# A change to a kernel

A Trainium2 kernel in raw Bass. Each change is traced through the code before it is run; then its result is given, and at the end why.

## The inputs

From the reference program:

~~~python
kernel_name = 'mk_recurrent_d1_jaxref_r8_3ea9d3'
~~~

The reference program's inputs, by name, type and shape:

~~~text
L0_attn_x: float32 [4, 512, 128]
L0_attn_Wq: float32 [8, 128, 128]
L0_attn_Wk: float32 [8, 128, 128]
L0_attn_Wv: float32 [8, 128, 128]
L0_ffn_ln_g: float32 [128]
L0_ffn_ln_b: float32 [128]
L0_ffn_w_qkv: float32 [3072, 128]
L0_ffn_w_lo: float32 [128, 1024]
L0_ffn_rt_q: float32 [2, 128]
L0_ffn_rt_kv: float32 [2, 128]
L0_ffn_qnorm_g: float32 [2, 128]
L0_ffn_cnorm_g: float32 [2, 128]
L0_ffn_null_kv: float32 [2, 2, 16, 1, 64]
L0_ffn_w_q: float32 [2, 1024, 128]
L0_ffn_w_kv: float32 [2, 2048, 128]
L0_ffn_w_out: float32 [2, 128, 1024]
~~~

## The kernel

This version passes the check below. Parts that the changes do not touch are left out, as marked.

~~~python
from contextlib import ExitStack
import numpy as np
import concourse.bass as bass
from concourse import mybir
P = 128
B, N, D = 4, 512, 128
BLK = N // P
NB = B * BLK
HA = 8
DH = 64
H = 16
PAIRS = H // 2
# ... lines 13 to 16 left out
G = 2
# ... lines 18 to 30 left out
SCALE = DH**-0.5
# ... lines 32 to 41 left out
def shape_constants():
    f = np.float32
    c = {}
    c["ident"] = np.eye(P, dtype=f)
# ... lines 46 to 85 left out
CONSTS = ["ident", "causal", "cos", "sin", "window", "rmask", "rinvk", "half", "eps", "iota", "base", "own", "fold"]
def build(nc, dram, out):
    ctx = ExitStack()
    with ctx:
# ... lines 90 to 99 left out
        ident = sb("ident", [P, P])
# ... lines 101 to 105 left out
        windowf = sb("windowf", [P, BLK * P])
        windowb = sb("windowb", [P, BLK * P], BF16)
        windowx = sb("windowx", [P, BLK * P], BF16)
        rmask = sb("rmask", [P, CTX])
        rinvk = sb("rinvk", [P, 1])
        half = sb("half", [P, 3])
        eps = sb("eps", [P, 2, NITER])
        iota = sb("iota", [P, CTX])
        base = sb("base", [P, 1])
        own = sb("own", [P, H])
        fold = sb("fold", [P, NQ])
        lng = sb("lng", [P, 1])
        lnb = sb("lnb", [P, 1])
        qg = sb("qg", [P, G])
        nkv = sb("nkv", [P, 2, G, PAIRS])
        cg = sb("cg", [P, G])
        cgs = sb("cgs", [P, G])
        rtq = sb("rtq", [P, G])
        rtk = sb("rtk", [P, G])
        NK = sb("NK", [P, G, H])
        NKT = sb("NKT", [H, G, D])
        NV = sb("NV", [H, G, D])
        gscr = sb("gscr", [P, D])
        RS = sb("RS", [P, CTX])
        RU = sb("RU", [P, CTX])
        RE = sb("RE", [P, CTX])
        rsmax = sb("rsmax", [P, 1])
        rm = sb("rm", [P, 1])
        rna = sb("rna", [P, 1])
        rsum = sb("rsum", [P, 1])
        rln = sb("rln", [P, 1])
        rm8 = sb("rm8", [P, 8])
        qhalf = sb("qhalf", [P, P])
        chosen = sb("chosen", [P, KV_ROWS], mybir.dt.uint32)
        xrows = nc.dram_tensor("xrows", (B * N, D), F32, kind="Internal").ap()
        qrow_t = sb("qrow_t", [P, Q_ROWS])
        qcode = sb("qcode", [P, BLK, G * B])
        rcount = sb("rcount", [P, BLK, G * B])
        rcnt = sb("rcnt", [P, BLK, B])
        EARLY = 14848
        early = sb("early", [P, EARLY])
        STAGE = 13824
        stage = sb("stage", [P, STAGE])
        def part(region, at, shape):
            size = int(np.prod(shape))
            names = "abcdef"[:len(shape)]
            v = region[:, at:at + size]
            if len(shape) == 1:
                return v, at + size
            spec = f"p ({' '.join(names)}) -> p {' '.join(names)}"
            return v.rearrange(spec, **{n: s for n, s in zip(names, shape)}), at + size
        o = 0
        xnT, o = part(early, o, [B, N])
        xlnT, o = part(early, o, [B, N])
        wqk, o = part(early, o, [2, 2, PAIRS // 2, P])
        wv, o = part(early, o, [PAIRS, P])
        bo, o = part(early, o, [PAIRS, D])
        dead_in_b = o
        GA, o = part(early, o, [HA, D])
        wvT, o = part(early, o, [HA, D])
        after_b = o
        wqk_in, o = part(early, o, [PAIRS, 2, 2, 2, DH // 2])
        assert o <= EARLY, o
        o = 0
        xn = sT[:].rearrange("p b (k d) -> p (b k) d", d=D)
        xh2 = loc[:].rearrange("p b (k d) -> p (b k) d", d=D)
        bv, o = part(stage, o, [PAIRS, D])
        aq, o = part(stage, o, [HA, D])
        ak, o = part(stage, o, [HA, D])
        RT, o = part(stage, o, [B, RT_ROWS])
        o = 5120
        before_routed = o
        nkb, o = part(stage, o, [G, PAIRS, H])
        nvb, o = part(stage, o, [G, PAIRS, H])
        routed_weights = o
        cq, o = part(stage, o, [G * PAIRS, D])
        ck, o = part(stage, o, [G * PAIRS, D])
        cv, o = part(stage, o, [G * PAIRS, D])
        co, o = part(stage, o, [G * PAIRS, D])
        assert o <= STAGE, o
        stats = sb("stats", [P, NB, 6])
        mv = sb("mv", [P, NB, 2])
        var3 = sb("var3", [P, 3, NB])
        rs3 = sb("rs3", [P, 3, NB])
        tmp3 = sb("tmp3", [P, 3, NB])
        o = 0
        yT, o = part(stage, o, [2, N])
        vN, o = part(stage, o, [2, BLK, D])
        simA, o = part(stage, o, [2, 3, N])
        assert o <= before_routed, o
        end_of_a = o
        o = 0
        pB, o = part(stage, o, [2, NW, P])
        pTB, o = part(stage, o, [NW, P])
        vS, o = part(stage, o, [2, BLK, P])
        vB, o = part(stage, o, [2, BLK, P])
        assert o <= before_routed, o
        o = routed_weights
        rc, o = part(stage, o, [2, 2, N])
        rs, o = part(stage, o, [2, 2, N])
        end_of_rope = o - B * KV_SETS * D
        axB, o = part(stage, STAGE - 2 * N, [2, N])
        rot, o = part(early, 0, [2, 2, N])
        qkT, o = part(early, after_b, [2, 2, 2, N])
        assert o <= EARLY, o
        nmB = sb("nmB", [P, 2, NW])
        rsB = sb("rsB", [P, 2, NW])
        riB = sb("riB", [P, NW])
        o = 0
        qsel, o = part(early, o, [G, B, 2 * P])
        pC, o = part(early, o, [3, 4, P])
        U, o = part(early, o, [WQ, H, NQ])
        assert o <= dead_in_b - PAIRS * D, o
        OHQ, o = part(early, dead_in_b, [NB, P])
        assert o <= after_b, o
        axC, o = part(early, after_b, [H, WQ, NQ])
        pTC, o = part(early, o, [2, 4 * P])
        assert o <= EARLY, o
        o = 0
        oT, o = part(stage, o, [B, BLK, G, W])
        OHS, o = part(stage, o, [2, BLK, P])
        oN, o = part(stage, o, [2, BLK, D])
        sN, o = part(stage, o, [2, BLK, D])
        assert o <= routed_weights, o
        o = before_routed
        XT, o = part(stage, o, [2, P])
        XN, o = part(stage, o, [6, D])
        res, o = part(stage, o, [NB, D])
        XF, o = part(stage, end_of_rope, [G * B, KV_SETS, D])
        yN, o = part(stage, end_of_rope + G * B * KV_SETS * D, [2, BLK, D])
        assert o <= STAGE, o
        eN, _ = part(stage, end_of_rope + (G * B * KV_SETS - 2 * BLK) * D, [2, BLK, D])
        nsC = sb("nsC", [P, G, B, WQ + 1, 4])
        nmC = sb("nmC", [P, 3, 4])
        dnC = sb("dnC", [P, 3, 4])
# ... lines 241 to 246 left out
        ps = ctx.enter_context(nc.psum_tensor("ps", [P, 8, N], F32))
        s_x = [sem(f"s_x{b}") for b in range(B)]
        s_ident = sem("s_ident")
        s_const = sem("s_const")
# ... lines 251 to 254 left out
        s_wb = sem("s_wb")
        s_wv = sem("s_wv")
# ... lines 257 to 265 left out
        s_xh2 = sem("s_xh2")
# ... lines 267 to 269 left out
        prep_out = sem("prep_out")
        prep_in = sem("prep_in")
# ... lines 272 to 281 left out
        y_out = sem("y_out")
        y_in = sem("y_in")
# ... lines 284 to 307 left out
        ax_in = sem("ax_in")
        out_done = sem("out_done")
        loc_in = sem("loc_in")
        code_out = sem("code_out")
        qcode_in = sem("qcode_in")
        ohq_in = sem("ohq_in")
        qsel_out = sem("qsel_out")
        qsel_in = sem("qsel_in")
        oT_zero = sem("oT_zero")
        u_out = sem("u_out")
        u_act = sem("u_act")
        u_dve = sem("u_dve")
        null_out = sem("null_out")
        null_in = sem("null_in")
        s_rows = sem("s_rows")
        chosen_in = sem("chosen_in")
        gathered = [sem(f"gathered_{i}") for i in range(G * B)]
        xn_in = sem("xn_in")
        xt_out = sem("xt_out")
        xt_in = sem("xt_in")
        csim_out = sem("csim_out")
        cmax_in = sem("cmax_in")
        cexp_in = sem("cexp_in")
        cnorm_in = sem("cnorm_in")
        cpT_out = sem("cpT_out")
        cpT_in = sem("cpT_in")
        cax_out = sem("cax_out")
        cax_in = sem("cax_in")
        pn16_in = sem("pn16_in")
        pnT_out = sem("pnT_out")
        pnT_in = sem("pnT_in")
        cout_out = sem("cout_out")
        cout_in = sem("cout_in")
        ft_out = sem("ft_out")
        ft_in = sem("ft_in")
        fin_out = sem("fin_out")
        y_ready = sem("y_ready")
        ohq_scaled = sem("ohq_scaled")
        oN_half = sem("oN_half")
        rcnt_in = sem("rcnt_in")
        e_ready = sem("e_ready")
        res_in = sem("res_in")
        s_out = sem("s_out")
        N_CONST = 2 + 5 + 1
        N_LATE = len(CONSTS) - 1 - 5 + 3
        def at_least(eng, s, n):
            if not isinstance(n, int) or n > 0:
                eng.wait_ge(s, n)
        def sweep(eng, n, body):
            body(0, True, False)
            with eng.Fori(1, n - 1) as i:
                body(i, False, False)
            body(n - 1, False, True)
        def sequences(eng, body):
            body(0, 0, 0, None)
            for g in range(G):
                if g > 0:
                    body(g, 0, g * B, (g - 1, B - 1, g * B - 1))
                with eng.Fori(1, B) as b:
                    body(g, b, b + g * B, (g, b - 1, b + (g * B - 1)))
        LAST = (G - 1, B - 1, G * B - 1)
        A_STEPS = [[(m, m * P, m * P, (m + 1) * P) for m in range(BLK)],
                   [(0, 0, P, N), (2, 3 * P, 3 * P, N)],
# ... lines 371 to 376 stand in the diff
        PLACED = 2 * 2 * 16
        W2C_LATE = 8
        W2C_IN_A = 8 - W2C_LATE
        W_NULL, W_W2C = 2 * UNITS, 2 * UNITS + 1
        @block.sync
        def _(sp):
            xv = dram["x"].rearrange("b (k p) d -> p (b k) d", p=P)
            def load_x(b):
                sp.dma_start(x[:, b * BLK:(b + 1) * BLK, :], xv[:, b * BLK:(b + 1) * BLK, :]).then_inc(s_x[b], 16)
            def load_scores(half8):
                heads = slice(HA // 2 * half8, HA // 2 * (half8 + 1))
                sp.dma_start(aq[:, heads, :], dram["Wq"][heads].rearrange("h e d -> e h d")).then_inc(s_wa[half8], 16)
                sp.dma_start(ak[:, heads, :], dram["Wk"][heads].rearrange("h e d -> e h d")).then_inc(s_wa[half8], 16)
            for b in range(B):
                load_x(b)
            load_scores(0)
            load_scores(1)
            sp.dma_start(ident[:], dram["ident"]).then_inc(s_ident, 16)
            sp.dma_start(rtq[:], dram["rt_q"]).then_inc(s_rtw, 16)
            sp.dma_start(rtk[:], dram["rt_kv"]).then_inc(s_rtw, 16)
            sp.dma_start(bv, dram["bv"]).then_inc(s_wb, 16)
            sp.dma_start(wvT, dram["WvT"]).then_inc(s_wv, 16)
            sp.dma_start(lng[:], dram["ln_g"]).then_inc(s_const, 16)
            sp.dma_start(lnb[:], dram["ln_b"]).then_inc(s_const, 16)
            early_tiles = {"rmask": rmask, "causal": causal, "rinvk": rinvk, "half": half, "eps": eps}
            for name, t in early_tiles.items():
                sp.dma_start(t[:], dram[name]).then_inc(s_const, 16)
            sp.dma_start(cg[:], dram["cg"]).then_inc(s_const, 16)
            sp.dma_start(qg[:], dram["qg"]).then_inc(s_late, 16)
            sp.dma_start(nkv[:], dram["null"]).then_inc(s_late, 16)
            late_tiles = {"cos": cos, "sin": sin, "window": windowf, "iota": iota, "base": base, "own": own, "fold": fold}
            for name, t in late_tiles.items():
                sp.dma_start(t[:], dram[name]).then_inc(s_late, 16)
            sp.dma_start(bo, dram["bo"]).then_inc(s_late, 16)
            for t, name, landed in ((cq, "cq", s_wc), (ck, "ck", s_wc), (cv, "cv", s_wo), (co, "co", s_wo)):
                sp.dma_start(t, dram[name]).then_inc(landed, 16)
            sp.dma_start(wqk_in.rearrange("p a k h f d -> p a (k h f d)"), dram["wqk"]).then_inc(s_wqk, 16)
            sp.wait_ge(logits_in, 1)
            for w in range(WQ):
                sp.dma_start(RS[Q_AT + G * B * w:Q_AT + G * B * (w + 1), 0:W],
                             RU[Q_AT:Q_AT + G * B, W * w:W * (w + 1)]).then_inc(s_spread, 16)
            sp.wait_ge(s_xhat, B)
            sp.dma_start(xrows.rearrange("(c p) d -> p c d", p=P), xhat[:]).then_inc(s_rows, 16)
            def place(j, qk, a):
                sp.wait_ge(rot_in, 2 * (2 * j + qk + 1))
                for f in range(2):
                    for h in range(2):
                        at, to = W * a + DH // 2 * h, DH * h + DH // 2 * f
                        sp.dma_start(qkT[to:to + DH // 2, j % 2, qk, a, :],
                                     rot[at:at + DH // 2, qk, f, :]).then_inc(qk_placed[qk][a], 16)
            for j in range(NG):
                if j >= 2:
                    for h in range(2):
                        sp.wait_ge(sim_out[h], 4 * (j - 1))
                for qk, a in ((0, 0), (1, 0), (0, 1), (1, 1)) if j == 0 else ((0, 0), (0, 1), (1, 0), (1, 1)):
                    place(j, qk, a)
            ov = out.rearrange("b (k p) d -> p (b k) d", p=P)
            for b in range(B - 1):
                sp.wait_ge(res_in, b + 1)
                sp.dma_start(ov[:, b * BLK:(b + 1) * BLK, :], res[:, b * BLK:(b + 1) * BLK, :]).then_inc(s_out, 16)
            for hf in range(2):
                at = slice((B - 1) * BLK + 2 * hf, (B - 1) * BLK + 2 * hf + 2)
                sp.wait_ge(res_in, B + hf)
# ... lines 440 to 442 left out
        def _(pool):
# ... lines 444 to 448 left out
            pool.tensor_copy(identb[:], ident[:])
# ... lines 450 to 462 left out
            pool.wait_ge(prep_in, J_GA + 2)
# ... lines 464 to 480 left out
            for qk in range(2):
                for f in range(2):
                    to = wqk[:, qk, f].rearrange("p j (a h d) -> p (j a) h d", a=2, h=2)
                    t = pool.tensor_scalar(to, wqk_in[:, :, qk, :, f, :], (SCALE, 1.0)[qk], None, ALU.mult)
# ... lines 485 to 533 left out
                if u + 1 < NU:
                    shifted(u + 1)
                if u + 4 < NU:
                    add(u + 4)
                if u < B:
                    pick_columns(u)
                if u == B:
                    pool.wait_ge(chosen_in, 1)
                if B <= u < B + B * KV_SETS:
                    gather(0, (u - B) // KV_SETS, 1 + (u - B) % KV_SETS)
            pool.drain()
            def fetch(g, b, k):
                it = g * B + b
                at_least(pool, cax_out, (it - 1) * WQ + k + 2)
                pool.tensor_copy(XN[:, k, :], xhat[:, b * BLK, :] if k == 0 else
                                 XF[:, (1 - g) * B + b, k - 1, :]).then_inc(xn_in, 1)
            pool.wait_ge(roped, NU)
            for g in range(G):
                for b in range(B):
                    it = g * B + b
                    pool.wait_ge(gathered[it], 16 * KV_SETS)
                    for k in range(KV_SETS + 1):
                        fetch(g, b, k)
                        if 1 <= it <= B and k > 0:
                            gather(1, it - 1, k)
                    if it == 0:
                        pool.wait_ge(loc_in, B)
                        pool.memset(oT[:], 0.0).then_inc(oT_zero, 1)
                        pool.wait_ge(qsel_out, B)
                        for c in range(NB):
                            at = OHQ[:, c, :]
                            t = pool.tensor_scalar(at, at, rcnt[:, c % BLK, c // BLK:c // BLK + 1], None, ALU.mult)
                        t.then_inc(ohq_scaled, 1)
        @block.tensor
        def _(pe):
            def bank(i, n=1):
                return ps[:, i] if n == 1 else ps[:, i:i + n]
            def job(k):
                at_least(pe, prep_in, k - 3)
                return bank(4 + k % 4)
            def product(to, j, lhs, rhs):
                for k in range(4):
                    h = 8 * (j // 2) + 2 * k + j % 2
                    rows = slice(DH * (h % 2), DH * (h % 2 + 1))
                    t = pe.matmul(to[:, k * D:(k + 1) * D], lhs[rows, h // 2, :], rhs[rows, h // 2, :],
                                  start=True, stop=True)
                return t
            for j in range(2):
                pe.wait_ge(s_wa[j], 32)
                to = job(J_GA + j)
                for k in range(4):
                    t = pe.matmul(to[:, k * D:(k + 1) * D], aq[:, 4 * j + k, :], ak[:, 4 * j + k, :],
                                  start=True, stop=True)
                t.then_inc(prep_out, 1)
            pe.wait_ge(s_ident, 16)
            for b in range(B):
                to = job(J_XNT + b)
                pe.wait_ge(s_xn, b + 1)
                for k in range(BLK):
                    t = pe.transpose(to[:, k * P:(k + 1) * P], xn[:, b * BLK + k, :], ident[:])
                t.then_inc(prep_out, 1)
            pe.wait_ge(prep_in, J_XNT + B)
            pe.wait_ge(s_rt, 1)
# ... lines 597 to 617 stand in the diff
            clear_sums(0)
            def a_y(h, b, jobs=0):
                u = 4 * h + b
                pe.wait_ge(g_loaded, h + 1)
                at_least(pe, v_in, u)
                if jobs:
                    pe.wait_ge(w_in, min(jobs, W_W2C + W2C_IN_A))
                pe.matmul(bank(7), gscr[:], xnT[:, b, :], start=True, stop=True).then_inc(y_out, 1)
            def a_v(h, b):
                u = 4 * h + b
                pe.wait_ge(y_in, u + 1)
                for k in range(BLK):
                    t = pe.matmul(ps[:, 7, k * D:(k + 1) * D], xnT[:, b, k * P:(k + 1) * P],
                                  wvT[:, bass.ds(h, 1), :].rearrange("p o d -> p (o d)"), start=True, stop=True)
                t.then_inc(v_out, 1)
            def a_scores(h, b, s):
                u = 4 * h + b
                if s == 0:
                    pe.wait_ge(y_in, u + 1)
                if s == 0:
                    at_least(pe, diag_in, u)
                else:
                    at_least(pe, relu_in, 2 * u + s - 2)
                for m, at, q0, q1 in A_STEPS[s]:
                    t = pe.matmul(ps[:, 4 + s, at:at + q1 - q0], xnT[:, b, m * P:(m + 1) * P],
                                  yT[:, b % 2, q0:q1], start=True, stop=True)
                t.then_inc(sc_out, 1)
            def a_sums(h, b, s):
                u = 4 * h + b
                if s == 0:
                    pe.wait_ge(v_in, u + 1)
                    pe.wait_ge(diag_in, u + 1)
                else:
                    pe.wait_ge(relu_in, 2 * u + s)
                for m, at, q0, q1 in A_STEPS[s]:
                    t = pe.matmul(ps[:, b, q0:q1], vN[:, b % 2, m, :], simA[:, b % 2, s, at:at + q1 - q0],
                                  start=False, stop=False, skip_group_check=True)
                return t
            def weights(job, prior):
                pe.wait_ge(v_in, prior)
                at_least(pe, w_in, job)
                if job == W_NULL:
                    pe.wait_ge(s_wc, 32)
                    pe.wait_ge(s_wo, 32)
                    pe.wait_ge(s_null, 1)
                    for p in range(PAIRS):
                        for i, (null, w) in enumerate(((nkb, cq), (nkb, cq), (nvb, co), (nvb, co))):
                            g = i % G
                            t = pe.matmul(ps[NQ * i:NQ * i + H, 7, 0:P], null[:, g, p, :], w[:, g * PAIRS + p, :],
                                          start=(p == 0), stop=(p == PAIRS - 1))
                            if p == PAIRS - 1 and i < 3:
                                t.then_inc(nulls_out, 1)
                else:
                    t = product(bank(7), job - W_W2C, cv, co)
                t.then_inc(w_out, 1)
            def score_weights(job, prior):
                pe.wait_ge(v_in, prior)
                at_least(pe, w_in, job)
                if job == 0:
                    pe.wait_ge(s_wc, 32)
                for k in range(4):
                    for j, i in ((job, 7), (job + 1, 3)):
                        h = 8 * (j // 2) + 2 * k + j % 2
                        rows = slice(DH * (h % 2), DH * (h % 2 + 1))
                        t = pe.matmul(ps[:, i, k * D:(k + 1) * D], cq[rows, h // 2, :], ck[rows, h // 2, :],
                                      start=True, stop=True)
                        if k == 3:
                            t.then_inc(w_out, 1)
            def close(b):
                pe.matmul(bank(b), identb[:], zerob[:], start=False, stop=True).then_inc(pv_done, 1)
            def b_project(s):
                j, qk = divmod(s, 2)
                b, p = divmod(2 * j, PAIRS)
                if s > 0:
                    pe.wait_ge(roped, s)
# ... lines 693 to 700 stand in the diff
                    more = not (last and b == UNITS - 1)
                    at = W_W2C + 2 * b
                    jobs = (at, at + 1) if last and 2 * b < W2C_IN_A else ()
                    ready = (0, 4, 6, 8)[b] if first else 0
                    a_scores(h, b, 0)
                    if b > 0:
                        a_sums(h, b - 1, 2)
                    elif not first:
                        a_sums(h - 1, UNITS - 1, 2)
                    if last and b > 0:
                        close(b - 1)
                    if not more:
                        pe.wait_ge(s_wq, 1)
                        pe.wait_ge(sT_in, 2)
# ... lines 715 to 720 stand in the diff
                    if first and b == 1:
                        pe.wait_ge(logits_in, 1)
                    if first and b > 0:
                        clear_sums(b)
                    a_sums(h, b, 0)
                    if first:
                        if b == 0:
                            score_weights(0, prior=4 * h + b + 2)
                    elif jobs and more:
                        weights(jobs[0], prior=4 * h + b + 2)
                    elif more:
                        a_v(nh, nb)
                    a_scores(h, b, 2)
                    a_sums(h, b, 1)
                    if jobs and more:
                        weights(jobs[1], prior=4 * h + b + 2)
                    if first and b < UNITS - 1:
                        score_weights(2 * b + 2, prior=4 * h + b + 2)
                    if first and b == UNITS - 1:
                        weights(W_NULL, prior=4 * h + b + 2)
            sweep(pe, HA, head)
            b_project(1)
            a_sums(HA - 1, UNITS - 1, 2)
            close(UNITS - 1)
            def code_columns():
                pe.wait_ge(codes, 2)
                pe.wait_ge(w_in, W_NULL + 1)
                pe.transpose(ps[:, 4, 0:KV_ROWS], RE[0:KV_ROWS, 0:NKV], ident[0:KV_ROWS, 0:KV_ROWS])
                rows = slice(Q_AT, Q_AT + Q_ROWS)
                for g in range(G):
                    pe.transpose(ps[:, 5, W + g * H:W + (g + 1) * H], NKT[:, g, :], ident[0:H, 0:H])
                pe.transpose(ps[:, 5, 0:Q_ROWS], qhalf[rows, :], ident[rows, rows]).then_inc(code_out, 1)
            def b_values(u):
                b, p = divmod(u, PAIRS)
                if u == 0:
                    pe.wait_ge(sT_in, UNITS - 1)
                if u >= 2:
                    pe.wait_ge(pT_in, 2 * (u - 1))
                for k in range(BLK):
                    t = pe.matmul(ps[:, 2, k * P:(k + 1) * P], xlnT[:, b, k * P:(k + 1) * P],
                                  wv[:, p, :], start=True, stop=True)
                t.then_inc(vB_out, 1)
            def b_scores(u):
                if u > 0:
                    pe.wait_ge(exp_in, 2 * u)
                for h, odd in ((0, 0), (1, 1), (0, 1), (1, 0)):
                    rows = slice(DH * h, DH * (h + 1))
                    pe.matmul(ps[W * odd:W * (odd + 1), 4 + h, :], identb[rows, rows],
                              (windowb if odd == h else windowx)[rows, :], start=True, stop=True)
                j, a = divmod(u, 2)
                for qk in range(2):
                    pe.wait_ge(qk_placed[qk][a], PLACED * (j + 1))
                qT, flat = qkT[:, j % 2, 0, a, :], qkT[:, j % 2, 1, a, :]
                kT = flat.rearrange("p (r i t) -> p r i t", r=2, t=W)
                for i in range(BLK):
                    for h, odd in ((0, 0), (1, 1), (0, 1), (1, 0)):
                        rows = slice(DH * h, DH * (h + 1))
                        w = 2 * i + odd
                        if odd or i == 0:
                            keys = kT[rows, :, i, :]
                        else:
                            keys = flat[rows, W * i:W * (i + 4)].rearrange("p (c t) -> p c t", t=W)[:, 0:4:3, :]
# ... lines 783 to 787 left out
            def b_turn_probs(u):
# ... lines 789 to 791 left out
                for h in range(2):
                    pe.wait_ge(norm_in, 2 * u + h + 1)
                    for i in range(BLK):
                        t = pe.transpose(ps[:, 2 + h, i * P:(i + 1) * P], pB[:, u % 2, BLK * h + i, :], ident[:])
# ... lines 796 to 810 left out
            def b_out(u):
                b, p = divmod(u, PAIRS)
# ... lines 813 to 815 left out
                for k in range(BLK):
                    to = slice(k * P, (k + 1) * P)
                    t = pe.matmul(ps[:, 7, to], axB[:, u % 2, to], bo[:, p, :], start=(p == 0 and k == 0),
                                  stop=(p == PAIRS - 1), skip_group_check=True)
# ... lines 820 to 830 left out
            def late_weights(n):
                for j in (n, n + 1):
                    pe.wait_ge(w_in, W_W2C + max(j - 1, W2C_IN_A))
                    product(bank(6 + j % 2), j, cv, co).then_inc(w_out, 1)
# ... lines 835 to 867 left out
            def turn(it, k):
                at_least(pe, xt_in, it * 6 + k)
                at_least(pe, xn_in, it * 6 + k + 1)
                pe.transpose(ps[:, 4, 0:P], XN[:, k, :], ident[:]).then_inc(xt_out, 1)
# ... lines 872 to 905 left out
            def turn_probs(it, w):
                pe.wait_ge(cnorm_in, it * WQ + w + 1)
                at_least(pe, cpT_in, it * WQ + w)
                for hg in range(4):
                    t = pe.transpose(ps[:, 3, hg * P:(hg + 1) * P], pC[:, w % 3, hg, :], ident[:])
# ... lines 911 to 985 left out
            def turn_back(b, early=True, late=True):
                at_least(pe, ft_in, 3 * b)
                if early:
                    for j in range(BLK):
                        to = slice(j * P, (j + 1) * P)
                        t = pe.transpose(ps[:, 4, to], OHQ[:, b * BLK + j, :], ident[:])
                    t.then_inc(ft_out, 1)
                    for j in range(BLK):
                        to = slice(j * P, (j + 1) * P)
                        t = pe.transpose(ps[:, 7, to], sT[:, b, to], ident[:])
                    t.then_inc(ft_out, 1)
                if late:
                    for j in range(BLK):
                        to = slice(j * P, (j + 1) * P)
                        t = pe.transpose(ps[:, 6, to], oT[:, b, j].rearrange("p g s -> p (g s)"), ident[:])
                    t.then_inc(ft_out, 1)
            def spread(b):
                pe.wait_ge(ft_in, 3 * b + 3)
                at_least(pe, y_ready, b)
                for j in range(BLK):
                    t = pe.matmul(ps[:, 5, j * P:(j + 1) * P], OHS[:, b % 2, j, :], oN[:, b % 2, j, :], start=True, stop=True)
                t.then_inc(fin_out, 1)
            def last_turn(b):
                pe.wait_ge(ft_in, 3 * b + 2)
                for hf in range(2):
                    for j in range(2):
                        t = pe.transpose(ps[:, (6, 4)[hf], j * P:(j + 1) * P],
                                         oT[:, b, 2 * hf + j].rearrange("p g s -> p (g s)"), ident[:])
                    t.then_inc(ft_out, 1)
            def last_spread(b):
                pe.wait_ge(y_ready, b)
                for hf in range(2):
                    pe.wait_ge((ft_in, oN_half)[hf], (3 * b + 3, 1)[hf])
                    for j in range(2):
                        t = pe.matmul(ps[:, (5, 3)[hf], j * P:(j + 1) * P], OHS[:, b % 2, 2 * hf + j, :],
                                      oN[:, b % 2, 2 * hf + j, :], start=True, stop=True)
                    t.then_inc(fin_out, 1)
            g, _, it = LAST
            turn_probs(it, 5)
            pe.wait_ge(ohq_scaled, 1)
            turn_back(0)
            mix(it, 4)
            turn_probs(it, 6)
            spread(0)
            mix(it, 5)
            null_probs(it)
            turn_back(1)
            mix(it, 6)
            spread(1)
            turn_back(2)
            project(g, it, 0)
            spread(2)
            turn_back(3, late=False)
            project(g, it, 1)
            pe.wait_ge(cout_in, G * B)
            last_turn(3)
            last_spread(3)
        @block.scalar
        def _(act):
            act.preload_act_table_set("natural_log_exp_and_others")
            act.wait_ge(s_var, 1)
            act.activation(tmp3[:, 0, :], var3[:, 0, :], ACT.Ln)
            act.drain()
# ... lines 1049 to 1055 stand in the diff
                                   ACT.Copy).then_inc(prep_in, 1)
            def by_half(to, j):
                at = 8 * (j // 2) + j % 2
                return to[:, at:at + 7:2, :]
            evacuate(J_GA, 2, GA)
            for b in range(B):
                act.activation(xnT[:, b, :], job(J_XNT + b), ACT.Copy).then_inc(prep_in, 1)
            act.wait_ge(s_var, 2)
# ... lines 1064 to 1075 stand in the diff
                else:
                    act.wait_ge(r_u, i)
                act.activation(RE[:], rmask[:] if first else RU[:], ACT.Exp, scale=eps[:, 0, bass.ds(i, 1)],
                               accum_out=rsum[:])
                act.drain()
                act.activation(rln[:], rsum[:], ACT.Ln, scale=rinvk[:, 0:1]).then_inc(r_l, 1)
            def a_y(h, b):
                act.wait_ge(y_out, 4 * h + b + 1)
                act.activation(yT[:, b % 2, :], ps[:, 7, :], ACT.Copy).then_inc(y_in, 1)
            def a_relu(h, b, s):
                act.wait_ge(sc_out, 3 * (4 * h + b) + s + 1)
                n = (N, 2 * P)[s - 1]
                act.activation(simA[:, b % 2, s, 0:n], ps[:, 4 + s, 0:n], ACT.Relu,
                               scale=1.0 / N).then_inc(relu_in, 1)
            def weights(job, at=7):
                act.wait_ge(w_out, job + 1)
                blocks = ps[:, at, :].rearrange("p (a b) -> p a b", b=D)
                if job == W_NULL:
                    act.wait_ge(nulls_out, 3)
                    for i in range(2 * G):
                        t = act.activation((NKT, NV)[i // G][:, i % G, :], ps[NQ * i:NQ * i + H, 7, 0:P], ACT.Copy)
                else:
                    to, gain, j = (G2, qg, job) if job < W_NULL else (W2C, cg, job - W_W2C)
                    g = j * G // 8
# ... lines 1100 to 1105 stand in the diff
                    if not (last and b == UNITS - 1):
                        a_y(*((h, b + 1) if b < UNITS - 1 else (h + 1, 0)))
                    busy = jobs is not None and not (last and 2 * b >= W2C_IN_A)
                    a_relu(h, b, 1)
                    if first and b == 0:
                        weights(0)
                        weights(1, 3)
                    elif busy and not first:
                        weights(jobs + 2 * b)
                    a_relu(h, b, 2)
                    if steps:
                        descend(4 * h + b, first=(first and b == 0))
                    if first and b < UNITS - 1:
                        weights(2 * b + 2)
                        weights(2 * b + 3, 3)
                    elif busy and not first:
                        weights(jobs + 2 * b + 1)
                if jobs == 0:
                    weights(W_NULL)
            head(0, first=True, steps=True, jobs=0)
            with act.Fori(1, STEP_HEADS) as h:
                head(h, steps=True)
            with act.Fori(STEP_HEADS, HA - 1) as h:
                head(h)
            head(HA - 1, last=True, jobs=W_W2C)
            def b_exp(u, h):
                act.wait_ge(max_in, 2 * u + h + 1)
                if h == 0 and u >= 2:
                    act.wait_ge(pT_out, 2 * (u - 1))
                for i in range(BLK):
                    at = BLK * h + i
                    t = act.activation(pB[:, u % 2, at, :], ps[:, 4 + h, i * P:(i + 1) * P], ACT.Exp,
                                       bias=nmB[:, u % 2, at:at + 1], accum_out=rsB[:, u % 2, at:at + 1])
                t.then_inc(exp_in, 1)
            def b_probs(u):
                for h in range(2):
                    act.wait_ge(pT_out, 2 * u + h + 1)
                    act.activation(pTB[:, BLK * h:BLK * (h + 1)], ps[:, 2 + h].rearrange("p (i n) -> p i n", n=P),
                                   ACT.Copy).then_inc(pT_in, 1)
            def b_mixed(u):
                act.wait_ge(ax_out, 2 * (u + 1))
                if u >= 2:
                    act.wait_ge(out_done, u - 1)
                act.activation(axB[:, u % 2, :], ps[:, 6, :], ACT.Copy).then_inc(ax_in, 1)
            def b_valued(u):
                act.wait_ge(vB_out, u + 1)
                act.activation(vB[:, u % 2], ps[:, 2, :].rearrange("p (k d) -> p k d", d=P), ACT.Copy).then_inc(vB_in, 1)
            def b_local(b):
                act.wait_ge(out_done, PAIRS * (b + 1))
                if b == 0:
                    act.wait_ge(rcnt_in, 1)
                for k in range(BLK):
                    to = slice(k * P, (k + 1) * P)
                    t = act.activation(loc[:, b, to], ps[:, 7, to], ACT.Copy, scale=rcnt[:, k, b:b + 1])
                t.then_inc(loc_in, 1)
            act.preload_act_table_set("exp_and_others")
            b_valued(0)
            for j in range(W2C_IN_A, 8):
                weights(W_W2C + j, 6 + j % 2)
            for u in range(NU):
                if u > 0:
                    b_probs(u - 1)
                b_exp(u, 0)
# ... lines 1169 to 1173 left out
                if u > 1 and u % PAIRS == 1:
                    b_local(u // PAIRS - 1)
            end = NU - 1
            def turned(it, k):
                act.wait_ge(xt_out, it * 6 + k + 1)
                act.activation(XT[:, k % 2, :], ps[:, 4, 0:P], ACT.Copy).then_inc(xt_in, 1)
            def expanded(g, it, s):
                act.wait_ge(u_out, it * 8 + s + 1)
                act.activation(U[:, :, 2 * s:2 * s + 2, :].rearrange("p w h q -> p h w q"),
                               ps[:, 0, 0:2 * WQ * NQ].rearrange("p (h w q) -> p h w q", h=2, q=NQ),
                               ACT.Copy, scale=cgs[:, g:g + 1]).then_inc(u_act, 1)
            def probs(it, w):
                n, k = (W if w == 0 else P), w % 3
                act.wait_ge(cmax_in, it * WQ + w + 1)
                for hg in range(4):
                    act.activation(pC[:, k, hg, 0:n], ps[:, 5 + k, hg * P:hg * P + n], ACT.Exp,
                                   bias=nmC[:, k, hg:hg + 1], accum_out=rsC[:, k, hg:hg + 1])
                act.activation(pnC[:, 4 * w:4 * w + 4], dnC[:, k, :], ACT.Exp).then_inc(cexp_in, 1)
            def probs_turned(it, w):
# ... lines 1193 to 1195 left out
                act.activation(pTC[0:n, w % 2, :], ps[0:n, 3, :], ACT.Copy).then_inc(cpT_in, 1)
            def mixed(it, w):
                act.wait_ge(cax_out, it * WQ + w + 1)
                act.activation(axC[:, :, w, :], ps[:, 2, :].rearrange("p (h q) -> p h q", q=NQ),
                               ACT.Copy).then_inc(cax_in, 1)
            def projected(g, b, it):
                act.wait_ge(cout_out, it + 1)
                act.activation(oT[:, bass.ds(b, 1), 0, g, NQ:].rearrange("p o s -> p (o s)"), ps[:, 0, 0:NQ], ACT.Copy)
                act.activation(oT[:, bass.ds(b, 1), 1:, g, :].rearrange("p o j s -> p (o j) s"),
                               ps[:, 0, NQ:WQ * NQ].rearrange("p (j s) -> p j s", s=W),
                               ACT.Copy).then_inc(cout_in, 1)
# ... lines 1207 to 1244 left out
            def turned_back(b, parts=(0, 1, 2)):
                for i in parts:
# ... lines 1247 to 1252 left out
                    act.activation(t[:, b % 2], ps[:, k, :].rearrange("p (j n) -> p j n", j=BLK),
                                   ACT.Copy).then_inc(ft_in, 1)
# ... lines 1255 to 1279 left out
            act.activation(oN[:, 1, 0:2], ps[:, 6, 0:2 * P].rearrange("p (j n) -> p j n", j=2), ACT.Copy).then_inc(ft_in, 1)
            last_exps(3)
        @block.vector
        def _(dve):
# ... lines 1284 to 1317 left out
            for k in range(NB):
                t = dve.tensor_scalar(xh2[:, k, :], xn[:, k, :], rs3[:, 1, k:k + 1], None, ALU.mult)
                if k % BLK == BLK - 1:
                    t.then_inc(s_xh2, 1)
            dve.wait_ge(s_const, 16 * N_CONST)
# ... lines 1323 to 1402 left out
            def head(h, first=False, steps=False, late=None, last=False):
                for b in range(UNITS):
# ... lines 1405 to 1410 left out
                    if first:
# ... lines 1412 to 1419 left out
                    if steps and not (first and b == 0):
# ... lines 1421 to 1427 left out
            head(0, first=True, steps=True)
# ... lines 1429 to 1497 left out
            def expanded(g, it, s):
                dve.wait_ge(u_out, it * 8 + s + 1)
                dve.tensor_scalar(U[:, :, 2 * s:2 * s + 2, :].rearrange("p w h q -> p h w q"),
                                  ps[:, 1, 0:2 * WQ * NQ].rearrange("p (h w q) -> p h w q", h=2, q=NQ),
                                  cgs[:, g:g + 1], None, ALU.mult).then_inc(u_dve, 1)
            def null_logits():
                dve.wait_ge(null_out, 1)
                for wi in range(4):
                    for h4 in range(4):
# ... lines 1507 to 1509 left out
                        t = dve.tensor_scalar(to[:, 0:2 * G * B:pick, wi, :], got[:, 0:2 * G * B:pick, :, h4], -SCALE,
# ... lines 1511 to 1618 left out
def kernel(L0_attn_x, L0_attn_Wq, L0_attn_Wk, L0_attn_Wv, L0_ffn_ln_g, L0_ffn_ln_b, L0_ffn_w_qkv, L0_ffn_w_lo,
# ... lines 1620 to 1626 left out
    rows = lambda w: w.reshape(PAIRS, P, D).transpose(1, 0, 2)
    grouped = lambda w: w.reshape(G * PAIRS, P, D).transpose(1, 0, 2)
    kv, null = a(L0_ffn_w_kv), a(L0_ffn_null_kv)
    arrays = {
# ... lines 1631 to 1633 left out
        "wqk": qkv[:2 * inner].reshape(2, PAIRS, P, D).transpose(3, 1, 0, 2).reshape(D, PAIRS, 2 * P),
        "bv": rows(qkv[2 * inner:]), "bo": rows(a(L0_ffn_w_lo).T),
        "qg": a(L0_ffn_qnorm_g).T, "cg": a(L0_ffn_cnorm_g).T,
# ... lines 1637 to 1639 left out
        "null": null.reshape(2, G, PAIRS, P).transpose(3, 0, 1, 2),
# ... lines 1641 to 1650 left out
~~~

## The check

Each version is built for the chip and then run in the instruction-level simulator with its race detector on. The run must end, and the outputs must be finite and agree with the reference within bounds. A version can fail by a data race, a semaphore race, a deadlock, NaN or inf, wrong values, a read of memory that it has not written, or a refusal by the build. The simulator fills memory that was never written with NaN and refuses most reads of bytes that still belong to an earlier tile. The race detector takes semaphore waits and drains, with what follows from them, as order. Queue order serves between TensorE's matmuls and transposes, except in the row-tile case below; on another engine it does not order a compute instruction's write after an earlier compute instruction's read, whatever the distance. It also counts as data races, when nothing orders them, two engines on one PSUM bank and 32-partition quadrant, reads included; two matmuls from different row tiles of one tiling mode into one bank and quadrant; and two Pool instructions in which different Q7 cores both read or both write the same 16 partitions, the cores being counted from each operand's start partition. A wait on an engine's compute instruction covers its earlier compute instructions. Most reads of SBUF or PSUM bytes last written under another tensor's name are refused, padding included.

## Change 1, to the kernel above

~~~diff
--- before.py
+++ after.py
@@ -371,6 +371,7 @@
                    [(1, 0, 2 * P, N)]]
         block = ctx.enter_context(nc.Block())
         J_GA, J_XNT, J_WV, J_XLNT, J_END = 0, 2, 6, 8, 12
+        LATE_BANK = {J_WV: 2, J_WV + 1: 3, J_XLNT: 6, J_XLNT + 1: 5, J_XLNT + 2: 2, J_XLNT + 3: 3}
         STEP_HEADS = NITER // UNITS
         NU = B * PAIRS
         NG = NU // 2
@@ -597,21 +598,7 @@
             for b in range(B):
                 t = pe.matmul(ps[0:RT_ROWS, 1, :], RT[:, b, :], xnT[:, b, :], start=(b == 0), stop=(b == B - 1))
             t.then_inc(logits, 1)
-            pe.wait_ge(s_wb, 16)
-            for j in range(2):
-                to = job(J_WV + j)
-                for k in range(4):
-                    t = pe.transpose(to[:, k * P:(k + 1) * P], bv[:, 4 * j + k, :], ident[:])
-                t.then_inc(prep_out, 1)
-            for b in range(B):
-                to = job(J_XLNT + b)
-                pe.wait_ge(s_xh2, b + 1)
-                for k in range(BLK):
-                    t = pe.transpose(to[:, k * P:(k + 1) * P], xh2[:, b * BLK + k, :], ident[:])
-                t.then_inc(prep_out, 1)
             pe.wait_ge(g_loaded, 1)
-            pe.wait_ge(prep_in, J_END)
-            pe.wait_ge(s_wv, 16)
             pe.wait_ge(s_zero, 1)
             def clear_sums(b):
                 pe.matmul(bank(b), identb[:], zerob[:], start=True, stop=False)
@@ -693,8 +680,27 @@
                 for f in range(2):
                     t = pe.matmul(bank(f), wqk[:, qk, f, p // 2, :], xlnT[:, b, :], start=True, stop=True)
                 t.then_inc(qk_out, 1)
+            def turned_values(j):
+                to = bank(LATE_BANK[J_WV + j])
+                for k in range(4):
+                    t = pe.transpose(to[:, k * P:(k + 1) * P], bv[:, 4 * j + k, :], ident[:])
+                t.then_inc(prep_out, 1)
+            def turned_tokens(b):
+                to = bank(LATE_BANK[J_XLNT + b])
+                pe.wait_ge(s_xh2, b + 1)
+                if b >= 2:
+                    pe.wait_ge(prep_in, J_WV + b - 1)
+                for k in range(BLK):
+                    t = pe.transpose(to[:, k * P:(k + 1) * P], xh2[:, b * BLK + k, :], ident[:])
+                t.then_inc(prep_out, 1)
             a_y(0, 0)
+            pe.wait_ge(s_wb, 16)
+            turned_values(0)
+            turned_values(1)
+            pe.wait_ge(s_wv, 16)
             a_v(0, 0)
+            for b in range(B):
+                turned_tokens(b)
             def head(h, first, last):
                 for b in range(UNITS):
                     nh, nb = (h, b + 1) if b < UNITS - 1 else (h + 1, 0)
@@ -715,6 +721,8 @@
                         b_project(0)
                     if more:
                         a_y(nh, nb, ready if first else at if last and b > 0 else W_NULL + 1)
+                    if first and b == 0:
+                        pe.wait_ge(prep_in, J_END)
                     a_scores(h, b, 1)
                     if more and (jobs or first):
                         a_v(nh, nb)
@@ -1049,7 +1057,7 @@
             act.activation(rs3[:, 0, :], tmp3[:, 0, :], ACT.Exp, scale=-0.5).then_inc(s_ln, 1)
             def job(k):
                 act.wait_ge(prep_out, k + 1)
-                return ps[:, 4 + k % 4, :]
+                return ps[:, 4 + k % 4 if k < J_WV else LATE_BANK[k], :]
             def evacuate(j0, n, to):
                 for j in range(n):
                     act.activation(to[:, 4 * j:4 * j + 4, :], job(j0 + j).rearrange("p (a b) -> p a b", b=D),
@@ -1064,12 +1072,6 @@
             act.activation(tmp3[:, 1:3, :], var3[:, 1:3, :], ACT.Ln)
             act.drain()
             act.activation(rs3[:, 1:3, :], tmp3[:, 1:3, :], ACT.Exp, scale=-0.5).then_inc(s_ln, 1)
-            evacuate(J_WV, 2, wv)
-            act.wait_ge(s_const, 16 * N_CONST)
-            for b in range(B):
-                act.activation(xlnT[:, b, :], job(J_XLNT + b), ACT.Identity, bias=lnb[:, 0:1],
-                               scale=lng[:, 0:1]).then_inc(prep_in, 1)
-            act.activation(cgs[:], cg[:], ACT.Copy, scale=SCALE)
             def descend(i, first=False):
                 if first:
                     act.wait_ge(r_start, 1)
@@ -1100,6 +1102,12 @@
                     t = act.activation(by_half(to, j), blocks, ACT.Copy, scale=gain[:, g:g + 1])
                 t.then_inc(w_in, 1)
             a_y(0, 0)
+            evacuate(J_WV, 2, wv)
+            act.wait_ge(s_const, 16 * N_CONST)
+            for b in range(B):
+                act.activation(xlnT[:, b, :], job(J_XLNT + b), ACT.Identity, bias=lnb[:, 0:1],
+                               scale=lng[:, 0:1]).then_inc(prep_in, 1)
+            act.activation(cgs[:], cg[:], ACT.Copy, scale=SCALE)
             act.wait_ge(s_late, 16 * N_LATE)
             def head(h, first=False, last=False, steps=False, jobs=None):
                 for b in range(UNITS):
~~~

### Trace

1. The diff, in order:
   - A new dict `LATE_BANK` maps jobs 6, 7 to PSUM banks 2, 3 and jobs 8 to 11 to banks 6, 5, 2, 3.
   - TensorE prologue: the `bv` transposes (jobs 6, 7), the `xh2` transposes (jobs 8 to 11) and the waits `s_wb`, `prep_in >= J_END` and `s_wv` leave it.
   - `turned_values` and `turned_tokens` are defined. They run around `a_y(0, 0)` and `a_v(0, 0)`, with the `s_wb` and `s_wv` waits.
   - In `head`, `pe.wait_ge(prep_in, J_END)` stands before `a_scores(h, b, 1)` on the first trip.
   - ScalarE `job(k)` takes its bank from `LATE_BANK` for k >= 6.
   - The ScalarE evacuations of `wv` and `xlnT`, the `s_const` wait and the `cgs` write move behind `a_y(0, 0)`.

2. Bank assignment of the early jobs. Both sides use 4 + k % 4 for k < 6: GA in banks 4, 5 and XNT in 6, 7, 4, 5. TensorE still has `pe.wait_ge(prep_in, J_XNT + B)`, that is 6, before the RT product in bank 1. All six early jobs are therefore read out before anything new is issued, and banks 4 to 7 are free for `a_y(0, 0)` (bank 7) and the tokens in banks 6 and 5.

3. Late jobs.
   - `turned_values(0)` writes bank 2 and reaches prep_out 7. `turned_values(1)` writes bank 3 and reaches 8.
   - `turned_tokens(0)` writes bank 6 and (1) writes bank 5.
   - (2) reuses bank 2. Does it wait for the read of job 6? `pe.wait_ge(prep_in, J_WV + b - 1)` gives 7 for b = 2, and job 6 is the seventh prep_in increment.
   - For b = 3 the wait is 8, for bank 3.
   - On ScalarE, `job(6)` waits prep_out 7, up to `job(11)`, which waits 12. The numbers match.

4. Use of those banks by the scores.
   - `a_scores(0, 0, 0)` writes bank 4, whose last reader was job 4, covered by prep_in 6.
   - `a_scores(0, 0, 1)` writes bank 5, `a_scores(0, 0, 2)` bank 6, and `score_weights(0)` banks 7 and 3.
   - All three of these stand behind the new `pe.wait_ge(prep_in, J_END)`, value 12, which covers every late read.
   - `clear_sums(0)` touches bank 0 only, and `clear_sums(2)` and `(3)` come later still.

5. Can the new order deadlock?
   - TensorE issues y_out 1 and the values, then in `a_v` waits y_in 1. ScalarE gives that after `act.wait_ge(y_out, ...)` alone.
   - ScalarE then needs prep_out 7 and 8, issued before `a_v`, and 9 to 12, which need `s_xh2`. VectorE produces `s_xh2` from `rs3[:, 1, ...]`, and ScalarE computes that before its `a_y(0, 0)`.
   - TensorE's `a_y(0, 1)` waits v_in 1. The line that increments it is left out, so nothing is claimed of it.
   - No cycle appears in the printed lines.

6. SBUF bytes of the moved reads. The removed block used to finish before `a_y(0, 0)`: `prep_in >= J_END` stood in front of it. Which region holds `bv`?
   - After `o = 0`, the `xn` and `xh2` lines do not advance o, so `bv, o = part(stage, o, [PAIRS, D])` covers stage columns 0 to 1023. Here PAIRS = 8 and D = 128.
   - Then `aq` covers 1024 to 2047, `ak` 2048 to 3071, and `RT` starts at 3072.
   - For phase A, `o = 0` again and `yT, o = part(stage, o, [2, N])` covers 0 to 1023, with N = 512. `vN` covers 1024 to 2047 and `simA` 2048 to 5119.
   - So `yT` lies exactly over `bv`.

7. Is `bv` dead when `yT` is first written?
   - ScalarE: `a_y(0, 0)` waits y_out >= 1, then `act.activation(yT[:, b % 2, :], ps[:, 7, :], ACT.Copy)` writes `yT[:, 0, :]`, stage columns 0 to 511, on 128 partitions.
   - TensorE: `a_y(0, 0)` gives `.then_inc(y_out, 1)`. Only after it come `pe.wait_ge(s_wb, 16)` and `turned_values(0)`, which transposes `bv[:, 0:4, :]`, stage columns 0 to 511. The bytes are the same.

8. Does any line order the two?
   - y_out 1 covers TensorE instructions up to the a_y matmul, not the transposes issued after it.
   - The first TensorE wait on ScalarE's write is `pe.wait_ge(y_in, u + 1)` inside `a_v`, after both `turned_values` calls.
   - `s_wb` counts the load of `bv` and says nothing of ScalarE. ScalarE waits for prep_out 7 only in `evacuate(J_WV, 2, wv)`, after its `a_y`.
   - So the ScalarE write and the TensorE reads of stage 0 to 511 are unordered. The Trainium skill's overview states that engines run in parallel, synchronize only through semaphores, and that unsynced access to one memory is a hazard.
   - If the write lands first, `wv` heads 0 to 3 are built from `yT` values, which would also give wrong numbers.

9. The other half: `yT[:, 1, :]`, columns 512 to 1023, is written by ScalarE's `a_y(0, 1)` after y_out 2. That matmul is issued after `turned_values(1)`, so its increment covers those reads. This half is ordered, and the fault is confined to columns 0 to 511.

10. Remaining overlaps.
    - `vN` over `aq` and the start of `simA` over `ak`: both sources are read in jobs 0 and 1, before prep_in 6.
    - `simA` over `RT`: `RT` is read in the bank 1 product, issued before y_out 1, and `simA` writers wait sc_out.
    - `xh2` lies in `loc`, outside stage. `wv` and `xlnT` lie in `early` at their own columns, clear of `wvT` and `GA`.
    - `cgs` is read by the `expanded` functions much later.

11. Operand legality: the moved transposes and activations keep their form and only change bank. ScalarE may read PSUM banks 2, 3, 5 and 6, and each output fills one bank of 512 fp32.

12. Weighing. The PSUM banks and counts are consistent and no deadlock is seen. The fault found is the ScalarE write of `yT[:, 0, :]` against the TensorE read of `bv[:, 0:4, :]`, which share stage columns 0 to 511 with nothing between them. It is unordered on every schedule, since no semaphore path exists, and it is met in the prologue before any wrong output could be compared. The forecast is a data race.

Verdict before the run: it fails with a data race (chance of passing: 3 in 100).

### Result

The version failed with a data race.

~~~text
RaceCondition: Single-core race (core 0)
WRITE(stage) without proper synchronization with prior op READ(stage) which is PE instruction #31, but this WRITE is only synchronized with PE instructions through #30.
Prior Instruction I-1227 :  PE Matmult wait:S[s_wb]>=16 out=[dt.float32@ps_set+1024:[[4096, 128], [1, 128]]] in=[dt.float32@ident_set:[[128, 128], [1, 128]], dt.float32@stage_set:[[13824, 128], [1, 128]]] start_tensor_calc=True stop_tensor_calc=True is_transpose=True tile_size=(128, 128) tile_position=(0, 0) 
Current Instruction I-4950 : ACT Activation wait:S[y_out]>=1 out=[dt.float32@stage_set:[[13824, 128], [1, 512]]] in=[dt.float32@ps_set+3584:[[4096, 128], [1, 512]], 0, 1, 0] func=ActivationFunctionType.Copy  update:S[y_in]++1
~~~

## Trying a fix

Steps 7 and 8 found this. PE #31, reading `stage` into `ps_set+1024` (bank 2), is the first transpose of `turned_values(0)`; #30 is the `a_y` matmul behind `y_out`. ScalarE's `yT` write from `ps_set+3584` (bank 7) must also wait for prep_out 7.

~~~diff
--- before.py
+++ after.py
@@ -1102,4 +1102,5 @@
                     t = act.activation(by_half(to, j), blocks, ACT.Copy, scale=gain[:, g:g + 1])
                 t.then_inc(w_in, 1)
+            act.wait_ge(prep_out, J_WV + 1)
             a_y(0, 0)
             evacuate(J_WV, 2, wv)
~~~

`J_WV + 1` is 7, the increment on the last transpose of `turned_values(0)`, so all four reads of columns 0 to 511 precede the write. TensorE reaches that increment without waiting on `y_in`, so no cycle is added. Columns 512 to 1023 stay ordered by y_out 2. Bank counts are unchanged; the remaining risk is a hidden dependence in left-out lines that relied on the old `prep_in` order. Chance of passing: 88 in 100.

The patched version passed the check.

The pass confirms that waiting for prep_out 7 orders the `bv` reads before the `yT` write, and that no second fault shows; the patched version was not run on a chip. The patch cures the fault. It gives up the overlap of ScalarE's first `yT` copy with `turned_values(0)`; the order of the moved work stays as the change made it. Issuing `turned_values(0)` with its `s_wb` wait ahead of TensorE's `a_y(0, 0)` would order the pair as well, through y_out 1 (not run).

## Why change 1 failed

The deciding rule, from the message and the Trainium skill's overview, is that engines run in parallel and only semaphores order them, so unsynced access to one memory is a hazard. Before the change TensorE's `pe.wait_ge(prep_in, J_END)` stood after the `bv` transposes and before `a_y(0, 0)`, so `bv` was dead when `yT` was first written. A chip would be exposed to corrupted `wv` too (not run).

The trace in hindsight. The forecast was right. Steps 6 to 8 decided it, and the result confirms the pair.

Step 8 is false in "`wv` heads 0 to 3": `bv[:, 0:4, :]` holds pairs 0 to 3, and with P = 128 and DH = 64 a pair is two heads, so heads 0 to 7.

Step 10 rests partly on left-out lines: "`simA` writers wait sc_out" is printed for `a_relu` only, not for slot 0, whose writer is left out, as are the `vN` writer and the declaration of `loc`. The pass of the patched version bears out, for the simulator, the PSUM bank counts of steps 2 to 4 and settles the open `v_in` doubt of step 5.

To carry over. When a change moves reads of an overlaid buffer past an instruction whose semaphore releases another engine's write, list every later tenant of those columns and check that its writer waits, directly or through other waits, for a semaphore count that is reached only after the moved reads.
